# Reassigning PSUM banks in a pre-norm graph attention kernel: the output projection shares the V and QK banks, and the transposed activations get a bank of their own

A Trainium2 kernel in raw Bass, reviewed for correctness before it was run.

## The reference

~~~python
import numpy as np
import jax
import jax.numpy as jnp
def _softmax(x, axis=-1):
    return jax.nn.softmax(x, axis=axis)
def _gelu(x):
    return jax.nn.gelu(x, approximate=True)
def _silu(x):
    return jax.nn.silu(x)
def _sigmoid(x):
    return jax.nn.sigmoid(x)
def _layernorm(x, axis=-1, eps=1e-05):
    m = jnp.mean(x, axis=axis, keepdims=True)
    v = jnp.var(x, axis=axis, keepdims=True)
    return (x - m) / jnp.sqrt(v + eps)
def _scatter_add(tgt, idx, src, axis=0):
    return tgt.at[idx].add(src)
def _segment_sum(src, seg, n):
    return jax.ops.segment_sum(src, seg, n)
kernel_name = 'mk_adj_preln_d1_adj_r2_c2107b'
def setup_inputs(seed: int=0):
    np.random.seed(seed)
    _w = jnp.asarray
    def _rec_inputs():
        import jax
        import jax.numpy as jnp
        _gk = jax.random.key(seed)
        x = -0.0001538 + 1 * jax.random.normal(jax.random.fold_in(_gk, 1), (128, 128, 384), jnp.float32)
        _a = jax.random.bernoulli(jax.random.fold_in(_gk, 2), 0.03125, (128, 128, 128))
        _a = jnp.logical_or(_a, jnp.eye(128, dtype=bool))
        adj = _a
        return (x, adj)
    x, adj = _rec_inputs()
    def _L0_gnn_setup():
        import jax, jax.numpy as jnp
        import numpy as np
        B, S, H = (4, 1024, 384)
        NUM_HEADS = 6
        HEAD_SIZE = H // NUM_HEADS
        NEG = -9000000000000000.0
        def _heads(x):
            b, s, _ = x.shape
            return x.reshape(b, s, NUM_HEADS, HEAD_SIZE).transpose(0, 2, 1, 3)
        key = jax.random.key(seed)
        ks = jax.random.split(key, 10)
        seq_inputs = jax.random.normal(ks[0], (B, S, H), dtype=jnp.float32)
        gm = jax.random.randint(ks[1], (B, S, S), 0, 2) > 0
        graph_mask = gm | jnp.eye(S, dtype=bool)[None]
        sc = 1.0 / np.sqrt(H)
        Wq = jax.random.normal(ks[2], (H, H), dtype=jnp.float32) * sc
        bq = jnp.zeros((H,), dtype=jnp.float32)
        Wk = jax.random.normal(ks[3], (H, H), dtype=jnp.float32) * sc
        bk = jnp.zeros((H,), dtype=jnp.float32)
        Wv = jax.random.normal(ks[4], (H, H), dtype=jnp.float32) * sc
        bv = jnp.zeros((H,), dtype=jnp.float32)
        Wf = jax.random.normal(ks[5], (H, H), dtype=jnp.float32) * sc
        bf = jnp.zeros((H,), dtype=jnp.float32)
        return {'seq_inputs': seq_inputs, 'Wq': Wq, 'bq': bq, 'Wk': Wk, 'bk': bk, 'Wv': Wv, 'bv': bv, 'Wf': Wf, 'bf': bf, 'graph_mask': graph_mask}
    _L0_gnn_all = _L0_gnn_setup()
    _L0_gnn_in = {k: v for k, v in _L0_gnn_all.items() if k in ('Wq', 'bq', 'Wk', 'bk', 'Wv', 'bv', 'Wf', 'bf')}
    del _L0_gnn_all
    return {'x': x, 'adj': adj, 'L0_gnn_Wq': _L0_gnn_in['Wq'], 'L0_gnn_bq': _L0_gnn_in['bq'], 'L0_gnn_Wk': _L0_gnn_in['Wk'], 'L0_gnn_bk': _L0_gnn_in['bk'], 'L0_gnn_Wv': _L0_gnn_in['Wv'], 'L0_gnn_bv': _L0_gnn_in['bv'], 'L0_gnn_Wf': _L0_gnn_in['Wf'], 'L0_gnn_bf': _L0_gnn_in['bf']}
def reference(x, adj, L0_gnn_Wq, L0_gnn_bq, L0_gnn_Wk, L0_gnn_bk, L0_gnn_Wv, L0_gnn_bv, L0_gnn_Wf, L0_gnn_bf):
    import jax
    import jax.numpy as jnp
    def _L0_gnn_ref(seq_inputs, Wq, bq, Wk, bk, Wv, bv, Wf, bf, graph_mask):
        import jax, jax.numpy as jnp
        import numpy as np
        B, S, H = (4, 1024, 384)
        NUM_HEADS = 6
        HEAD_SIZE = H // NUM_HEADS
        NEG = -9000000000000000.0
        def _heads(x):
            b, s, _ = x.shape
            return x.reshape(b, s, NUM_HEADS, HEAD_SIZE).transpose(0, 2, 1, 3)
        q = _heads(seq_inputs @ Wq + bq)
        k = _heads(seq_inputs @ Wk + bk)
        v = _heads(seq_inputs @ Wv + bv)
        scores = jnp.einsum('bhqd,bhkd->bhqk', q, k) / np.sqrt(HEAD_SIZE)
        bias = jnp.where(graph_mask, 0.0, NEG)[:, None]
        probs = jax.nn.softmax(scores + bias, axis=-1)
        ctx = jnp.einsum('bhqk,bhkd->bhqd', probs, v)
        ctx = ctx.transpose(0, 2, 1, 3).reshape(seq_inputs.shape[0], seq_inputs.shape[1], H)
        return ctx @ Wf + bf
    h = jnp.maximum(_layernorm(x, axis=-1), 0.0)
    x = x + _L0_gnn_ref(h, L0_gnn_Wq, L0_gnn_bq, L0_gnn_Wk, L0_gnn_bk, L0_gnn_Wv, L0_gnn_bv, L0_gnn_Wf, L0_gnn_bf, adj)
    return x
_drawn_inputs = setup_inputs
def setup_inputs(seed=0):
    import zlib
    import numpy as np
    out = dict(_drawn_inputs(seed))
    spreads = {'L0_gnn_bq': (0.0, 0.67),
     'L0_gnn_bk': (0.0, 0.8),
     'L0_gnn_bv': (0.0, 0.1),
     'L0_gnn_bf': (0.0, 0.1)}
    factors = {}
    for name, (base, spread) in spreads.items():
        noise = np.random.default_rng([zlib.crc32(name.encode()), seed]).standard_normal(out[name].shape)
        drawn = base * np.exp(spread * noise) if base else spread * noise
        out[name] = jnp.asarray(drawn.astype(out[name].dtype))
    for name, factor in factors.items():
        out[name] = (out[name] * factor).astype(out[name].dtype)
    return out
~~~

## The kernel before

This version passed the check below.

~~~python
from contextlib import ExitStack
import concourse.bass as bass
from concourse import mybir
F32 = mybir.dt.float32
F32R = mybir.dt.float32r
U8 = mybir.dt.uint8
ALU = mybir.AluOpType
ACT = mybir.ActivationFunctionType
P = 128
RING = 8
GROUP = 4
LEAD_H = 8
LEAD_V = 4
LEAD_X = 3
NORM_EPS = 1e-5
MASKED = 9000000000000000.0
def bass_preln_graph_attention(nc, x, adj, Wq, bq, Wk, bk, Wv, bv, Wf, bf, out):
    B, S, H = x.shape
    C = H // P
    D = 64
    NH = H // D
    HALF = NH // 2
    ROOT = 0.125
    O_RING = 4
    TILES = 2 * C
    SHARE = [[0], [1, 2], [3, 4], [5]]
    assert S == P and H == C * P and C == 3 and D * NH == H and B % RING == 0
    START, FIRST = -LEAD_H, GROUP
    LOOPS = (B - LEAD_H - FIRST) // RING
    AFTER, END = FIRST + RING * LOOPS, B + 1
    with ExitStack() as ctx:
        def sb(name, shape, dt=F32):
            return ctx.enter_context(nc.sbuf_tensor(name, shape, dt))
        def psum(name, shape):
            return ctx.enter_context(nc.psum_tensor(name, shape, F32))
        def sem(name):
            return ctx.enter_context(nc.semaphore(name))
        w_raw = sb("w_raw", [P, 4, C, H])
        w_hi = sb("w_hi", [P, 4, C, H], F32R)
        w_lo = sb("w_lo", [P, 4, C, H], F32R)
        bias_qk = sb("bias_qk", [P, TILES])
        bv_rows = sb("bv_rows", [P, H])
        bf_rows = sb("bf_rows", [P, H])
        ident = sb("ident", [P, P])
        minus_half = sb("minus_half", [P, 1])
        x_in = sb("x_in", [P, RING, H])
        x_bf = sb("x_bf", [P, RING, H])
        h_rows = sb("h_rows", [P, 2, H])
        hT_hi = sb("hT_hi", [P, C, RING, P], F32R)
        hT_lo = sb("hT_lo", [P, C, RING, P], F32R)
        qkT = sb("qkT", [P, TILES, 2, GROUP * P])
        v_rows = sb("v_rows", [P, RING, H])
        adj_in = sb("adj_in", [P, 2, GROUP, P], U8)
        mask = sb("mask", [P, 2, P])
        neg_scores = sb("neg_scores", [P, NH, P])
        neg_max = sb("neg_max", [P, NH])
        probs = sb("probs", [P, NH, P])
        row_sum = sb("row_sum", [P, NH])
        inv_sum = sb("inv_sum", [P, NH])
        probs_n = sb("probs_n", [P, NH, P])
        pT = sb("pT", [P, 2, NH, P])
        cT_hi = sb("cT_hi", [P, 2, C, P], F32R)
        cT_lo = sb("cT_lo", [P, 2, C, P], F32R)
        out_rows = sb("out_rows", [P, O_RING, H])
        bn = sb("bn", [P, 2, 6])
        mean_var = sb("mean_var", [P, 2, 2])
        var_eps = sb("var_eps", [P, 2, 1])
        rstd = sb("rstd", [P, 2, 1])
        shift = sb("shift", [P, 2, 1])
        ps_even = psum("ps_even", [P, 512])
        ps_odd = psum("ps_odd", [P, 512])
        ps_pT = psum("ps_pT", [P, 2, 512])
        ps_ctx = psum("ps_ctx", [P, 512])
        ps_io = psum("ps_io", [P, 512])
        ps_v = psum("ps_v", [P, 512])
        ps_qk = psum("ps_qk", [P, 512])
        w_loaded = [sem(f"w_loaded{i}") for i in range(4)]
        b_loaded = sem("b_loaded")
        x_loaded = [sem(f"x_loaded{i}") for i in range(RING)]
        adj_loaded = [sem(f"adj_loaded{i}") for i in range(2)]
        out_stored = [sem(f"out_stored{i}") for i in range(O_RING)]
        zeroed = sem("zeroed")
        consts_ready = sem("consts_ready")
        w_hi_ready = sem("w_hi_ready")
        w_lo_ready = sem("w_lo_ready")
        bn_done = sem("bn_done")
        moments = sem("moments")
        var_ready = sem("var_ready")
        rstd_done = sem("rstd_done")
        norm_ready = sem("norm_ready")
        h_ready = sem("h_ready")
        hT_ready = sem("hT_ready")
        hT_hi_ready = sem("hT_hi_ready")
        hT_split = sem("hT_split")
        qk_ready = sem("qk_ready")
        qk_drained = sem("qk_drained")
        v_ready = sem("v_ready")
        v_drained = sem("v_drained")
        x_bf_ready = sem("x_bf_ready")
        mask_ready = sem("mask_ready")
        scores_ready = sem("scores_ready")
        masked = sem("masked")
        exp_done = sem("exp_done")
        inv_ready = sem("inv_ready")
        probs_ready = sem("probs_ready")
        pT_ready = sem("pT_ready")
        pT_drained = sem("pT_drained")
        ctx_ready = sem("ctx_ready")
        cT_hi_ready = sem("cT_hi_ready")
        cT_split = sem("cT_split")
        proj_ready = sem("proj_ready")
        out_ready = sem("out_ready")
        pool_passed, dve_passed = sem("pool_passed"), sem("dve_passed")
        adj_rows = adj
        w_dram = [w.rearrange("(c p) n -> p c n", p=P) for w in (Wq, Wk, Wv, Wf)]
        def count(it, s, per=1, plus=0):
            return it * (RING * per) + (s * per + plus)
        def lap(it, s, ring=RING):
            return it * (RING // ring) + (s // ring + 1)
        def wait(eng, semaphore, value):
            if not isinstance(value, int) or value > 0:
                eng.wait_ge(semaphore, value)
        def held(eng, value):
            return value if isinstance(value, int) else eng.snap(value)
        def inside(it, s):
            return not isinstance(it, int) or 0 <= s < B
        def run(eng, step):
            for s in range(START, FIRST):
                step(0, s)
            with eng.Fori(0, LOOPS) as it:
                for s in range(FIRST, FIRST + RING):
                    step(it, s)
            for s in range(AFTER, END):
                step(0, s)
        def group_tiles(it, s):
            g = s // GROUP + 1
            if isinstance(it, int) and not 0 <= g < B // GROUP:
                return []
            return [(t, it * (2 * TILES) + (g * TILES + t)) for t in SHARE[s % GROUP]]
        def tiles_before(it, s, place):
            s -= 1
            while len(SHARE[s % GROUP]) <= place:
                s -= 1
            g = s // GROUP + 1
            return it * (2 * TILES) + (g * TILES + SHARE[s % GROUP][place] + 1)
        block = ctx.enter_context(nc.Block())
        @block.sync
        def _(sp):
            LEAD = 11
            def at(it, s):
                return held(sp, count(it, s))
            def load_x(it, s):
                if inside(it, s):
                    here = at(it, s)
                    wait(sp, x_bf_ready, count(it, s, plus=1 - RING))
                    wait(sp, h_ready, count(it, s, plus=1 - RING))
                    sp.dma_start(x_in[:, s % RING, :], x[bass.ds(here, 1), :, :].rearrange("b p n -> (b p) n")).then_inc(x_loaded[s % RING], 16)
            def load_adj(it, s):
                if inside(it, s) and s % GROUP == 0:
                    here, made = at(it, s), held(sp, count(it, s, plus=-GROUP))
                    if not isinstance(it, int):
                        sp.wait_ge(adj_loaded[s // GROUP % 2], 16)
                    wait(sp, mask_ready, made)
                    sp.dma_start(adj_in[:, s // GROUP % 2, :, :], adj_rows[:, bass.ds(here, GROUP), :]).then_inc(adj_loaded[s // GROUP % 2], 16)
            def store(it, s):
                here = at(it, s)
                wait(sp, out_ready, count(it, s, plus=1))
                sp.dma_start(out[bass.ds(here, 1), :, :].rearrange("b p n -> (b p) n"), out_rows[:, s % O_RING, :]).then_inc(out_stored[s % O_RING], 16)
            for s in range(LEAD):
                load_x(0, s)
                if s < LEAD - GROUP:
                    load_adj(0, s)
            loops = (B - LEAD) // RING
            with sp.Fori(0, loops) as it:
                for s in range(RING):
                    store(it, s)
                    load_x(it, s + LEAD)
                    load_adj(it, s + LEAD - GROUP)
            for s in range(RING * loops, B):
                store(0, s)
                load_x(0, s + LEAD)
                load_adj(0, s + LEAD - GROUP)
            for i in range(O_RING):
                sp.wait_ge(out_stored[i], 16 * (B // O_RING))
        @block.gpsimd
        def _(pool):
            pool.memset(ident[:], 0.0).then_inc(zeroed, 1)
            pool.memset(minus_half[:], -0.5).then_inc(consts_ready, 1)
            pool.wait_ge(zeroed, 1)
            pool.affine_select(out=ident[:], in_=ident[:], compare_op=ALU.not_equal, fill=1.0, base=0,
                               pattern=[[-1, P]], channel_multiplier=1).then_inc(consts_ready, 1)
            pool.wait_ge(b_loaded, 64)
            pool.wait_ge(consts_ready, 2)
            def norm_factors(it, s):
                if not inside(it, s):
                    return
                r = s % 2
                wait(pool, h_ready, count(it, s, plus=-1))
                wait(pool, var_ready, count(it, s, plus=1))
                pool.tensor_tensor(rstd[:, r, :], var_eps[:, r, :], minus_half[:], ALU.pow).then_inc(rstd_done, 1)
                wait(pool, rstd_done, count(it, s, plus=1))
                pool.sem_inc(pool_passed)
                pool.tensor_scalar(shift[:, r, :], mean_var[:, r, 0:1], rstd[:, r, :], -1.0, ALU.mult, ALU.mult).then_inc(norm_ready, 1)
            def make_mask(it, s):
                if not inside(it, s):
                    return
                wait(pool, masked, count(it, s - 2, NH, NH))
                wait(pool, adj_loaded[s // GROUP % 2], lap(it, s) * 16)
                pool.sem_inc(pool_passed)
                pool.tensor_scalar(mask[:, s % 2, :], adj_in[:, s // GROUP % 2, s % GROUP, :], -1.0,
                                   MASKED / ROOT, ALU.add, ALU.mult).then_inc(mask_ready, 1)
            def add_bf(it, s):
                if not inside(it, s):
                    return
                wait(pool, out_ready, count(it, s, plus=1 - RING))
                wait(pool, x_loaded[s % RING], lap(it, s) * 16)
                pool.tensor_tensor(x_bf[:, s % RING, :], x_in[:, s % RING, :], bf_rows[:], ALU.add).then_inc(x_bf_ready, 1)
            def normalise(it, s):
                if not inside(it, s):
                    return
                wait(pool, pT_ready, count(it, s))
                wait(pool, inv_ready, count(it, s, plus=1))
                pool.sem_inc(pool_passed)
                for h in range(NH):
                    last = pool.tensor_scalar(probs_n[:, h, :], probs[:, h, :], inv_sum[:, h:h + 1], 1.0,
                                              ALU.mult, ALU.mult)
                last.then_inc(probs_ready, 1)
            def step(it, s):
                norm_factors(it, s + LEAD_H)
                make_mask(it, s + 1)
                add_bf(it, s + LEAD_X)
                normalise(it, s)
            run(pool, step)
        @block.scalar
        def _(act):
            act.dma_start(w_raw[:, 0, :, :], w_dram[0]).then_inc(w_loaded[0], 16)
            act.dma_start(w_raw[:, 1, :, :], w_dram[1]).then_inc(w_loaded[1], 16)
            with nc.allow_non_contiguous_dma("biases, a column for each chunk of features"):
                act.dma_start(bias_qk[:, 0:C], bq.rearrange("(c p) -> p c", p=P)).then_inc(b_loaded, 16)
                act.dma_start(bias_qk[:, C:TILES], bk.rearrange("(c p) -> p c", p=P)).then_inc(b_loaded, 16)
            act.dma_start(bv_rows[:], bv.rearrange("(a n) -> a n", a=1).broadcast_to([P, H])).then_inc(b_loaded, 16)
            act.dma_start(bf_rows[:], bf.rearrange("(a n) -> a n", a=1).broadcast_to([P, H])).then_inc(b_loaded, 16)
            act.dma_start(w_raw[:, 2, :, :], w_dram[2]).then_inc(w_loaded[2], 16)
            act.dma_start(w_raw[:, 3, :, :], w_dram[3]).then_inc(w_loaded[3], 16)
            act.wait_ge(b_loaded, 64)
            def layer_norm(it, s):
                if not inside(it, s):
                    return
                wait(act, hT_ready, count(it, s, plus=-1))
                wait(act, x_loaded[s % RING], lap(it, s) * 16)
                wait(act, norm_ready, count(it, s, plus=1))
                act.activation(h_rows[:, s % 2, :], x_in[:, s % RING, :], ACT.Relu,
                               bias=shift[:, s % 2, :], scale=rstd[:, s % 2, :]).then_inc(h_ready, 1)
            def exps(it, s):
                if not inside(it, s):
                    return
                wait(act, probs_ready, count(it, s))
                for h in range(NH):
                    wait(act, masked, count(it, s, NH, h + 1))
                    last = act.activation(probs[:, h, :], neg_scores[:, h, :], ACT.Exp,
                                          bias=neg_max[:, h:h + 1], scale=-1.0, accum_out=row_sum[:, h:h + 1])
                last.then_inc(exp_done, 1)
            def hT_to_hi(it, s):
                if not inside(it, s):
                    return
                wait(act, hT_ready, count(it, s, plus=1))
                act.activation(hT_hi[:, :, s % RING, :], ps_io[:, 0:H].rearrange("p (c n) -> p c n", c=C),
                               ACT.Copy).then_inc(hT_hi_ready, 1)
            def drain_qk(it, s):
                for place, (t, number) in enumerate(group_tiles(it, s)):
                    wait(act, qk_ready, number + 1)
                    act.activation(qkT[:, t, (s // GROUP + 1) % 2, :], (ps_qk, ps_v)[place][:, :], ACT.Identity,
                                   bias=bias_qk[:, t:t + 1]).then_inc(qk_drained, 1)
            def drain_pT(it, s):
                if not inside(it, s):
                    return
                wait(act, pT_ready, count(it, s, plus=1))
                act.activation(pT[:, s % 2, :, :].rearrange("p (b h) n -> p b (h n)", b=2), ps_pT[:, :, 0:HALF * P],
                               ACT.Copy).then_inc(pT_drained, 1)
            def step(it, s):
                layer_norm(it, s + LEAD_H)
                exps(it, s)
                hT_to_hi(it, s + LEAD_H)
                drain_qk(it, s)
                drain_pT(it, s)
                if s == START:
                    for i in range(4):
                        act.wait_ge(w_loaded[i], 16)
                        act.activation(w_hi[:, i, :, :], w_raw[:, i, :, :], ACT.Copy).then_inc(w_hi_ready, 1)
            run(act, step)
        @block.tensor
        def _(pe):
            pe.wait_ge(consts_ready, 2)
            def three_passes(o, hi, lo, w_hi_part, w_lo_part, stationary_w=False):
                n = 0
                for c in range(C):
                    for a, w in ((hi, w_hi_part), (hi, w_lo_part), (lo, w_hi_part)):
                        lhsT, rhs = (w(c), a(c)) if stationary_w else (a(c), w(c))
                        last = pe.matmul(o, lhsT, rhs, start=(n == 0), stop=(n == 3 * C - 1))
                        n += 1
                return last
            def scores(it, s):
                if not inside(it, s):
                    return
                g = s // GROUP
                if s % GROUP == 0:
                    wait(pe, qk_drained, it * (2 * TILES) + (g + 1) * TILES)
                wait(pe, masked, count(it, s, NH))
                j = (s % GROUP) * P
                for h in range(NH):
                    rows = slice(D * (h % 2), D * (h % 2) + D)
                    bank = (ps_even, ps_odd)[h % 2]
                    last = pe.matmul(bank[:, (h // 2) * P:(h // 2 + 1) * P],
                                     qkT[rows, h // 2, g % 2, j:j + P], qkT[rows, C + h // 2, g % 2, j:j + P],
                                     start=True, stop=True)
                last.then_inc(scores_ready, 1)
            def context(it, s):
                if not inside(it, s):
                    return
                wait(pe, v_drained, count(it, s, plus=1))
                wait(pe, cT_split, count(it, s))
                wait(pe, pT_drained, count(it, s, plus=1))
                for h in range(NH):
                    o = D * (h % 2)
                    last = pe.matmul(ps_ctx[o:o + D, (h // 2) * P:(h // 2 + 1) * P],
                                     v_rows[:, s % RING, h * D:(h + 1) * D], pT[:, s % 2, h, :],
                                     start=True, stop=True)
                last.then_inc(ctx_ready, 1)
            def transpose_h(it, s):
                if not inside(it, s):
                    return
                wait(pe, out_ready, count(it, s - LEAD_H - 1))
                wait(pe, hT_split, count(it, s))
                wait(pe, h_ready, count(it, s, plus=1))
                for c in range(C):
                    last = pe.transpose(ps_io[:, c * P:(c + 1) * P], h_rows[:, s % 2, c * P:(c + 1) * P], ident[:])
                last.then_inc(hT_ready, 1)
            def project_v(it, s):
                if not inside(it, s):
                    return
                step_s = s - LEAD_V
                if isinstance(it, int) and s == 0:
                    pe.wait_ge(w_lo_ready, 3)
                wait(pe, v_drained, count(it, s))
                wait(pe, qk_drained, tiles_before(it, step_s, 1))
                wait(pe, hT_split, count(it, s, plus=1))
                r = s % RING
                three_passes(ps_v[:, 0:H], lambda c: hT_hi[:, c, r, :], lambda c: hT_lo[:, c, r, :],
                             lambda c: w_hi[:, 2, c, :], lambda c: w_lo[:, 2, c, :]).then_inc(v_ready, 1)
            def project_qk(it, s):
                g = s // GROUP + 1
                slots = slice(g % 2 * GROUP, g % 2 * GROUP + GROUP)
                for place, (t, number) in enumerate(group_tiles(it, s)):
                    if t == 0:
                        wait(pe, hT_split, count(it, g * GROUP, plus=GROUP))
                    if place:
                        wait(pe, v_drained, count(it, s + LEAD_V, plus=1))
                    else:
                        wait(pe, qk_drained, tiles_before(it, s, 0))
                    i, m = t // C, t % C
                    cols = slice(m * P, (m + 1) * P)
                    three_passes(ps_qk[:, :] if place == 0 else ps_v[:, :],
                                 lambda c: hT_hi[:, c, slots, :], lambda c: hT_lo[:, c, slots, :],
                                 lambda c: w_hi[:, i, c, cols], lambda c: w_lo[:, i, c, cols],
                                 stationary_w=True).then_inc(qk_ready, 1)
            def project_out(it, s):
                if not inside(it, s):
                    return
                if isinstance(it, int) and s == 0:
                    pe.wait_ge(w_lo_ready, 4)
                if not isinstance(it, int) or s + 1 + LEAD_H < B:
                    wait(pe, hT_split, count(it, s + 1 + LEAD_H, plus=1))
                else:
                    wait(pe, out_ready, count(it, s))
                wait(pe, cT_split, count(it, s, plus=1))
                r = s % 2
                three_passes(ps_io[:, 0:H], lambda c: cT_hi[:, r, c, :], lambda c: cT_lo[:, r, c, :],
                             lambda c: w_hi[:, 3, c, :], lambda c: w_lo[:, 3, c, :]).then_inc(proj_ready, 1)
            def transpose_probs(it, s):
                if not inside(it, s):
                    return
                wait(pe, pT_drained, count(it, s))
                wait(pe, probs_ready, count(it, s, plus=1))
                for h in range(NH):
                    c = (h % HALF) * P
                    last = pe.transpose(ps_pT[:, h // HALF, c:c + P], probs_n[:, h, :], ident[:])
                last.then_inc(pT_ready, 1)
            def step(it, s):
                scores(it, s)
                context(it, s - 1)
                transpose_h(it, s + LEAD_H)
                project_v(it, s + LEAD_V)
                project_qk(it, s)
                project_out(it, s - 1)
                transpose_probs(it, s)
            run(pe, step)
        @block.vector
        def _(dve):
            def row_moments(it, s):
                if not inside(it, s):
                    return
                r = s % 2
                wait(dve, norm_ready, count(it, s, plus=-1))
                wait(dve, x_loaded[s % RING], lap(it, s) * 16)
                dve.bn_stats(bn[:, r, :], x_in[:, s % RING, :]).then_inc(bn_done, 1)
                wait(dve, bn_done, count(it, s, plus=1))
                dve.sem_inc(dve_passed)
                dve.bn_aggr(mean_var[:, r, :], bn[:, r, :]).then_inc(moments, 1)
                wait(dve, moments, count(it, s, plus=1))
                dve.tensor_scalar(var_eps[:, r, :], mean_var[:, r, 1:2], NORM_EPS, None, ALU.add).then_inc(var_ready, 1)
            def mask_and_max(it, s):
                if not inside(it, s):
                    return
                wait(dve, mask_ready, count(it, s, plus=1))
                wait(dve, scores_ready, count(it, s, plus=1))
                dve.sem_inc(dve_passed)
                for h in range(NH):
                    bank = (ps_even, ps_odd)[h % 2]
                    dve.tensor_tensor_reduce(neg_scores[:, h, :], bank[:, (h // 2) * P:(h // 2 + 1) * P],
                                             mask[:, s % 2, :], -ROOT, 3.0e38, ALU.add, ALU.min,
                                             neg_max[:, h:h + 1]).then_inc(masked, 1)
            def split_context(it, s):
                if not inside(it, s):
                    return
                r = s % 2
                wait(dve, ctx_ready, count(it, s, plus=1))
                dve.tensor_copy(cT_hi[:, r, :, :].rearrange("p c n -> p (c n)"), ps_ctx[:, 0:H]).then_inc(cT_hi_ready, 1)
                wait(dve, cT_hi_ready, count(it, s, plus=1))
                dve.tensor_tensor(cT_lo[:, r, :, :].rearrange("p c n -> p (c n)"), ps_ctx[:, 0:H],
                                  cT_hi[:, r, :, :].bitcast(F32).rearrange("p c n -> p (c n)"),
                                  ALU.subtract).then_inc(cT_split, 1)
            def invert_sums(it, s):
                if not inside(it, s):
                    return
                wait(dve, exp_done, count(it, s, plus=1))
                dve.reciprocal(inv_sum[:], row_sum[:]).then_inc(inv_ready, 1)
            def hT_to_lo(it, s):
                if not inside(it, s):
                    return
                wait(dve, hT_hi_ready, count(it, s, plus=1))
                dve.tensor_tensor(hT_lo[:, :, s % RING, :], ps_io[:, 0:H].rearrange("p (c n) -> p c n", c=C),
                                  hT_hi[:, :, s % RING, :].bitcast(F32), ALU.subtract).then_inc(hT_split, 1)
            def drain_v(it, s):
                if not inside(it, s):
                    return
                wait(dve, v_ready, count(it, s, plus=1))
                dve.tensor_tensor(v_rows[:, s % RING, :], ps_v[:, 0:H], bv_rows[:], ALU.add).then_inc(v_drained, 1)
            def residual(it, s):
                if not inside(it, s):
                    return
                wait(dve, x_bf_ready, count(it, s, plus=1))
                wait(dve, out_stored[s % O_RING], (lap(it, s, O_RING) - 1) * 16)
                wait(dve, proj_ready, count(it, s, plus=1))
                dve.tensor_tensor(out_rows[:, s % O_RING, :], ps_io[:, 0:H], x_bf[:, s % RING, :],
                                  ALU.add).then_inc(out_ready, 1)
            def step(it, s):
                row_moments(it, s + LEAD_H)
                mask_and_max(it, s)
                split_context(it, s - 1)
                if s == START:
                    dve.wait_ge(b_loaded, 64)
                    for i in range(4):
                        dve.wait_ge(w_hi_ready, i + 1)
                        dve.tensor_tensor(w_lo[:, i, :, :], w_raw[:, i, :, :], w_hi[:, i, :, :].bitcast(F32),
                                          ALU.subtract).then_inc(w_lo_ready, 1)
                invert_sums(it, s)
                hT_to_lo(it, s + LEAD_H)
                drain_v(it, s + LEAD_V)
                residual(it, s - 1)
            run(dve, step)
_INS = ["x", "adj", "L0_gnn_Wq", "L0_gnn_bq", "L0_gnn_Wk", "L0_gnn_bk", "L0_gnn_Wv", "L0_gnn_bv", "L0_gnn_Wf", "L0_gnn_bf"]
def kernel(**inputs):
    import numpy as _np
    import concourse.bacc as _bacc
    from concourse import mybir as _mybir
    from concourse.bass_utils import run_bass_kernel_spmd as _run
    nc = _bacc.Bacc("TRN2", target_bir_lowering=False, num_devices=1)
    arrays, args = {}, []
    for name in _INS:
        a = _np.asarray(inputs[name])
        if name == "adj":
            a = a.transpose(1, 0, 2)
        a = _np.ascontiguousarray(a)
        arrays[f"in_{name}_dram"] = a
        args.append(nc.dram_tensor(f"in_{name}_dram", a.shape, _mybir.dt.from_np(a.dtype), kind="ExternalInput").ap())
    shape = inputs["x"].shape
    args.append(nc.dram_tensor("out_0_dram", shape, _mybir.dt.from_np(_np.dtype("float32")), kind="ExternalOutput").ap())
    bass_preln_graph_attention(nc, *args)
    r = _run(nc, [arrays], core_ids=[0])
    return r.results[0]["out_0_dram"]
~~~

## The change

The transposed normalised rows and the output projection used to share one PSUM bank, `ps_io`, so each had to wait for the other to be drained. This version gives the transposes the bank `ps_hT` and puts the output projection in whichever of `ps_v` and `ps_qk` the current step uses less, chosen by `out_bank`. The waits on the tensor engine are rewritten for the new sharing. `project_v` moves ahead of `transpose_h`, so the value projection can start before the next rows are normalised.

~~~diff
--- before.py
+++ after.py
@@ -70,9 +70,9 @@
         ps_even = psum("ps_even", [P, 512])
         ps_odd = psum("ps_odd", [P, 512])
         ps_pT = psum("ps_pT", [P, 2, 512])
         ps_ctx = psum("ps_ctx", [P, 512])
-        ps_io = psum("ps_io", [P, 512])
+        ps_hT = psum("ps_hT", [P, 512])
         ps_v = psum("ps_v", [P, 512])
         ps_qk = psum("ps_qk", [P, 512])
         w_loaded = [sem(f"w_loaded{i}") for i in range(4)]
         b_loaded = sem("b_loaded")
@@ -136,8 +136,10 @@
             g = s // GROUP + 1
             if isinstance(it, int) and not 0 <= g < B // GROUP:
                 return []
             return [(t, it * (2 * TILES) + (g * TILES + t)) for t in SHARE[s % GROUP]]
+        def out_bank(s):
+            return (ps_v, ps_qk)[len(SHARE[s % GROUP]) - 1]
         def tiles_before(it, s, place):
             s -= 1
             while len(SHARE[s % GROUP]) <= place:
                 s -= 1
@@ -263,9 +265,9 @@
             def hT_to_hi(it, s):
                 if not inside(it, s):
                     return
                 wait(act, hT_ready, count(it, s, plus=1))
-                act.activation(hT_hi[:, :, s % RING, :], ps_io[:, 0:H].rearrange("p (c n) -> p c n", c=C),
+                act.activation(hT_hi[:, :, s % RING, :], ps_hT[:, 0:H].rearrange("p (c n) -> p c n", c=C),
                                ACT.Copy).then_inc(hT_hi_ready, 1)
             def drain_qk(it, s):
                 for place, (t, number) in enumerate(group_tiles(it, s)):
                     wait(act, qk_ready, number + 1)
@@ -328,21 +330,21 @@
                 last.then_inc(ctx_ready, 1)
             def transpose_h(it, s):
                 if not inside(it, s):
                     return
-                wait(pe, out_ready, count(it, s - LEAD_H - 1))
                 wait(pe, hT_split, count(it, s))
                 wait(pe, h_ready, count(it, s, plus=1))
                 for c in range(C):
-                    last = pe.transpose(ps_io[:, c * P:(c + 1) * P], h_rows[:, s % 2, c * P:(c + 1) * P], ident[:])
+                    last = pe.transpose(ps_hT[:, c * P:(c + 1) * P], h_rows[:, s % 2, c * P:(c + 1) * P], ident[:])
                 last.then_inc(hT_ready, 1)
             def project_v(it, s):
                 if not inside(it, s):
                     return
                 step_s = s - LEAD_V
                 if isinstance(it, int) and s == 0:
                     pe.wait_ge(w_lo_ready, 3)
                 wait(pe, v_drained, count(it, s))
+                wait(pe, out_ready, count(it, step_s - 1))
                 wait(pe, qk_drained, tiles_before(it, step_s, 1))
                 wait(pe, hT_split, count(it, s, plus=1))
                 r = s % RING
                 three_passes(ps_v[:, 0:H], lambda c: hT_hi[:, c, r, :], lambda c: hT_lo[:, c, r, :],
@@ -367,15 +369,17 @@
                 if not inside(it, s):
                     return
                 if isinstance(it, int) and s == 0:
                     pe.wait_ge(w_lo_ready, 4)
-                if not isinstance(it, int) or s + 1 + LEAD_H < B:
-                    wait(pe, hT_split, count(it, s + 1 + LEAD_H, plus=1))
-                else:
-                    wait(pe, out_ready, count(it, s))
+                tiles = group_tiles(it, s + 1)
+                if len(tiles) == 2:
+                    wait(pe, qk_drained, tiles[0][1] + 1)
+                elif inside(it, s + 1 + LEAD_V):
+                    wait(pe, v_drained, count(it, s + 1 + LEAD_V, plus=1))
+                wait(pe, out_ready, count(it, s))
                 wait(pe, cT_split, count(it, s, plus=1))
                 r = s % 2
-                three_passes(ps_io[:, 0:H], lambda c: cT_hi[:, r, c, :], lambda c: cT_lo[:, r, c, :],
+                three_passes(out_bank(s + 1)[:, 0:H], lambda c: cT_hi[:, r, c, :], lambda c: cT_lo[:, r, c, :],
                              lambda c: w_hi[:, 3, c, :], lambda c: w_lo[:, 3, c, :]).then_inc(proj_ready, 1)
             def transpose_probs(it, s):
                 if not inside(it, s):
                     return
@@ -387,10 +391,10 @@
                 last.then_inc(pT_ready, 1)
             def step(it, s):
                 scores(it, s)
                 context(it, s - 1)
+                project_v(it, s + LEAD_V)
                 transpose_h(it, s + LEAD_H)
-                project_v(it, s + LEAD_V)
                 project_qk(it, s)
                 project_out(it, s - 1)
                 transpose_probs(it, s)
             run(pe, step)
@@ -437,9 +441,9 @@
             def hT_to_lo(it, s):
                 if not inside(it, s):
                     return
                 wait(dve, hT_hi_ready, count(it, s, plus=1))
-                dve.tensor_tensor(hT_lo[:, :, s % RING, :], ps_io[:, 0:H].rearrange("p (c n) -> p c n", c=C),
+                dve.tensor_tensor(hT_lo[:, :, s % RING, :], ps_hT[:, 0:H].rearrange("p (c n) -> p c n", c=C),
                                   hT_hi[:, :, s % RING, :].bitcast(F32), ALU.subtract).then_inc(hT_split, 1)
             def drain_v(it, s):
                 if not inside(it, s):
                     return
@@ -450,9 +454,9 @@
                     return
                 wait(dve, x_bf_ready, count(it, s, plus=1))
                 wait(dve, out_stored[s % O_RING], (lap(it, s, O_RING) - 1) * 16)
                 wait(dve, proj_ready, count(it, s, plus=1))
-                dve.tensor_tensor(out_rows[:, s % O_RING, :], ps_io[:, 0:H], x_bf[:, s % RING, :],
+                dve.tensor_tensor(out_rows[:, s % O_RING, :], out_bank(s + 1)[:, 0:H], x_bf[:, s % RING, :],
                                   ALU.add).then_inc(out_ready, 1)
             def step(it, s):
                 row_moments(it, s + LEAD_H)
                 mask_and_max(it, s)
~~~

## The check

The check is the build for the chip, then a run in the instruction-level simulator with its race detector on. The run must end, and the outputs must be finite and agree with the reference within bounds. The ways it can end:

A. it passes
B. a data race: two accesses to the same memory (SBUF, PSUM or DRAM) that nothing orders, a PSUM bank conflict among them
C. a semaphore race: a wait that different increments can meet, or an increment or clear that is not ordered with a wait and can change what the wait sees
D. deadlock or hang: instructions wait on each other for ever, whether the build finds the cycle, the simulator stops, or the run times out
E. NaN or inf turns up in an output or on the way
F. wrong values: finite, but they differ from the reference by more than the check allows
G. a read of memory that was never written or still holds another tile's data, or an access out of bounds
H. the build refuses the kernel: no space, an operand or instruction that the hardware rules do not allow, or a check of the builder such as low-precision accumulation
I. the chip stops the program with an error

## The review, before the run

Constants: B=128, START=-8, FIRST=4, LOOPS=14. The loop covers steps 4 to 115 and the tail 116 to 128. Step s runs `project_v(s+4)`, `transpose_h(s+8)`, `project_qk(s)` and `project_out(s-1)`. `SHARE` gives one tile when s%4 is 0 or 3 and two when it is 1 or 2.

**Bank choice.** `project_out(s-1)` and `residual(s-1)` both use `out_bank(s+1)` on their own argument, so both select by step s. The period of 4 divides RING, so loop steps pick the same bank as absolute steps. No `ps_io` reference remains, and the bank total is still 8.

**ps_v.**
- `project_v(s+4)` waits `v_drained` ≥ s+4, `out_ready` ≥ s-1 through `count(it, step_s - 1)`, and the last second-place tile through `tiles_before(it, step_s, 1)`. Those are all the earlier readers: `drain_v(s+3)`, `residual(s-2)` and ACT's `drain_qk`.
- A second tile waits `v_drained` ≥ s+5.
- In a one-tile step the output projection waits `v_drained` ≥ s+5 and `out_ready` ≥ s-1.

**ps_qk, the place that deserves the least trust.**
- In a two-tile step `project_out` waits `qk_drained` ≥ `tiles[0][1] + 1`, so the first tile has been drained. At step 1 that is tile 7, value 8.
- The next step's first tile waits only for `tiles_before(it, s, 0)`, which says nothing about `residual`. The cover comes from `project_v`, earlier in PE order: at step s+1 it waits `out_ready` ≥ s, which is `residual(s-1)`.
- That cover would vanish where `project_v` returns early, at s+4 ≥ 128, so s ≥ 124. There g is at least 32 and `group_tiles` returns an empty list, so no tile is left unprotected.
- At step 125 the projection enters `ps_qk` with no tile wait. `scores(124)` has already waited `qk_drained` ≥ 192, every tile. Steps 124 to 128 order successive outputs by `wait(pe, out_ready, count(it, s))`.

The Trainium skill's "PSUM — Partial Sum Buffer" says two engines touching one bank and quadrant together raise a collision. ACT and DVE now both read `ps_v` and `ps_qk`, but a PE write gated on the earlier reader's semaphore always separates them.

**ps_hT.** `transpose_h(s+8)` waits `hT_split` ≥ s+8. DVE raises that after waiting on ACT's `hT_hi_ready`, so both readers are finished. Dropping its `out_ready` wait is right, since no output lives there.

**Deadlock.**
- `project_v(s+4)` needs only work from DVE and ACT steps up to s-1, including the final `residual(s-2)`. That needs `project_out(s-2)` from PE step s-1.
- Inside step s: `row_moments`, `norm_factors`, `layer_norm`, `transpose_h`, `hT_to_hi`, `hT_to_lo`, `drain_v`, then a second QK tile. `transpose_h` still precedes `project_qk`, so `drain_v`, queued behind `hT_to_lo`, can be reached.
- `project_out` waits for `drain_qk` of a tile already issued, or for that `drain_v`, plus `split_context`. The chain has no cycle.

**SBUF rings after the reorder.** `hT_to_hi(s+8)` overwrites slot s%8. Its readers on PE were `project_v(s)` at step s-4 and the previous group's `project_qk`, all ahead of `transpose_h(s+8)`. `cT_*`, `pT`, `v_rows`, `qkT` and `h_rows` keep their own waits, and none depended on the removed ones.

**Boundaries and counts.** Early waits with non-positive integers are skipped. `out_ready`, `v_drained` and `qk_drained` each have one in-order producer, with totals 128, 128 and 192. No wait exceeds a reachable value. `w_lo_ready` ≥ 3 is still taken in `project_v(0)` before the first QK tile.

**Accumulation and numerics.** Every `three_passes` starts with `start=True` and closes with `stop=True` before the bank changes use. Sharing a bank between 384 and 512 columns is therefore harmless. The arithmetic is unchanged.

**Build.** One more dynamic wait per PE step, in expression forms already used, is a small risk.

Chances: A 0.91, B 0.03, C 0.01, D 0.02, E 0.003, F 0.01, G 0.005, H 0.01, I 0.002.
Forecast: A

## The result

The version passed the check.

## Why

The run ended with no race reported and with values inside the bounds. The argument below is read from the code; no run with a part left out is shown.

**Output in `ps_v`, then the next value projection.** In a one-tile step, `project_out` writes `ps_v` and `residual`, the last item of the DVE step, reads it. While value projections remain, the next PE write there is `project_v`, now early in the following step. Its new line `wait(pe, out_ready, count(it, step_s - 1))` orders the two. At step 4 the output of sequence 3 sits in `ps_v`. At step 5 `project_v(9)` waits for `out_ready` ≥ 4, which is `residual(3)`.

Without that line, the other waits before `project_v(9)` reach only work that DVE queues ahead of `residual(3)`: `masked` ≥ 30, `cT_split` ≥ 4 and `v_drained` ≥ 9. The value projection could then overwrite an output still being read (not run). Moving `project_v(9)` ahead of `transpose_h(13)`, whose `h_ready` ≥ 14 wait needs DVE work queued behind `residual(3)`, makes this explicit wait matter here.

**Output in `ps_qk`, then the next first tile.** `tiles_before(it, s, 0)` counts only ACT drains. At step 122 it asks for 188, which says nothing of `residual(120)`, the reader of the output written to `ps_qk` in step 121. `project_v(126)`, earlier in step 122, waits for `out_ready` ≥ 121 and closes this. From step 124 `project_v` returns early, but `group_tiles` is empty as well.

**First tile, then output in one step.** `wait(pe, qk_drained, tiles[0][1] + 1)` holds the output back until ACT has drained the first tile. At step 1 that is tile 7 and value 8. Without the `+ 1`, a count of 7 would show only tiles 0 to 6 drained (not run).

**The end of the sequence.** Step 124 puts sequence 123's output in `ps_v` with no `v_drained` wait of its own. `project_out(122)`, one step earlier, already waited for `v_drained` ≥ 128. At step 125 no undrained tile is left in `ps_qk`, because `scores(124)` waited for `qk_drained` ≥ 192. After that, `wait(pe, out_ready, count(it, s))` orders the outputs.

**Writer and reader choose the same bank.** `project_out(it, s - 1)` and `residual(it, s - 1)` both use `out_bank(s + 1)`, and the pattern of 4 divides the loop's 8 steps. Using `out_bank(s)` in one of them would read another bank's contents in some steps (not run).

**Progress.** On PE, `transpose_h` still precedes `project_qk`. On DVE, `hT_to_lo` precedes `drain_v`. If the transpose came after the tiles, PE would stand at the second tile's `v_drained` wait while DVE stood in `hT_to_lo`, waiting for that transpose through ACT (not run).

The evidence does not settle whether every wait is needed, nor whether the change is faster.

## On a chip

The Trainium skill's "PSUM — Partial Sum Buffer" says that a same-bank, same-quadrant overlap of two engines raises an error and can corrupt data, so the chip depends on the same semaphore waits holding under real timing. Nothing shown tells how the real rounding of the float32r copies compares with the simulator's, or whether the new bank sharing saves time.

## The review in hindsight

The forecast was right. The deciding step was to ask who protects `ps_qk` when the tile wait ignores `residual`: "The cover comes from `project_v`, earlier in PE order". It then checked where that cover ends, at step 124, and found that the tiles end there too. The bank choice and the deadlock chain were also tied to lines.

Two places are thinner than they read. For `ps_v`, the review says that a one-tile step waits for `v_drained` ≥ s+5. At steps 124, 127 and 128 the `elif inside(it, s + 1 + LEAD_V)` branch is skipped, so that wait is absent. The first entry, at step 124, is safe because `project_out(122)` had already waited for 128; the review worked out only the `ps_qk` counterpart at step 125.

It also says that ACT and DVE "now both read `ps_v` and `ps_qk`". They already shared `ps_v` before the change; of the two banks, DVE is a new reader only of `ps_qk`. Neither point alters the result.

## What to carry to other kernels

When a PSUM bank gains a new tenant, list every later writer of that bank and find the wait that covers the new reader; it may sit in an earlier instruction of the same engine rather than beside the write. Then check the steps where that covering code returns early, at the start and the end of the sequence, with real counts. When code is moved ahead on an in-order engine, check which waits it used to follow and whether the waiting engine's queue can still reach the work it needs.
